# A change to a kernel

A Trainium2 kernel in raw Bass. Each change is traced through the code before it is run; then its result is given, and at the end why.

## The inputs

From the reference program:

~~~python
kernel_name = 'mk_xattn_ffn_d1_seqx_r4_c6fb13'
~~~

The reference program's inputs, by name, type and shape:

~~~text
x: float32 [4, 512, 256]
ctx_1024: float32 [4, 1024, 256]
L0_xattn_Wq: float32 [256, 256]
L0_xattn_bq: float32 [256]
L0_xattn_Wo: float32 [256, 256]
L0_xattn_bo: float32 [256]
L0_ffn_wg1: float32 [256, 64]
L0_ffn_bg1: float32 [64]
L0_ffn_wg2: float32 [64, 40]
L0_ffn_bg2: float32 [40]
L0_ffn_We: float32 [20, 256, 256]
L0_ffn_be: float32 [20, 256]
~~~

## The kernel

This version passes the check below. Parts that the changes do not touch are left out, as marked.

~~~python
from contextlib import ExitStack
import concourse.bass as bass
from concourse import mybir
ALU = mybir.AluOpType
ACT = mybir.ActivationFunctionType
AX_X = mybir.AxisListType.X
F32 = mybir.dt.float32
F32R = mybir.dt.float32r
U32 = mybir.dt.uint32
P = 128
B, L, S, D = 4, 512, 1024, 256
H = 16
E = D // H
KC = D // P
NX = 20
HID = D // 4
GH = 4
NG = H // GH
LT = L // P
ST = S // P
NT = B * LT
SCALE = float(E) ** -0.5
EPS = 1e-5
VW = E + 1
PAIRS = NX // 2
PER_GROUP = GH * S // (2 * KC * 2 * D)
LOADS = 8
RAW = 3
Q_SLABS = (0, 0, 1)
K_SLABS = (0, 1, 0)
MROW = 3 * E
HI, LO = 0, 1
TERMS = [(a, w, k) for a, w in ((HI, HI), (LO, HI), (HI, LO)) for k in range(KC)]
def wait(eng, sem, value):
    if not isinstance(value, int) or value > 0:
        eng.wait_ge(sem, value)
def mixed_kernel(nc, x, ctx_in, wq, bq, wo, bo, wg1, bg1, wg2, bg2, we, be, out):
    q_parts = nc.dram_tensor("q_parts", [B, 2, NG, GH, E, L], F32, kind="Internal").ap()
    k_parts = nc.dram_tensor("k_parts", [B, 2, NG, GH, E, S], F32, kind="Internal").ap()
    attn_rows = nc.dram_tensor("attn_rows", [B, L, D], F32, kind="Internal").ap()
    v_parts = nc.dram_tensor("v_parts", [B, NG, P, ST, GH * VW], F32, kind="Internal").ap()
    with ExitStack() as whole:
        def kept(name, shape, dt):
            return whole.enter_context(nc.sbuf_tensor(name, shape, dt))
        psum = whole.enter_context(nc.psum_tensor("psum", [P, 8, 512], F32))
        ident = kept("ident", [P, P], F32)
        wo_t = kept("wo_t", [P, 2, KC, D], F32R)
        wg1_t = kept("wg1_t", [P, 2, KC, P], F32R)
        w_t = kept("w_t", [P, PAIRS, 2, KC, 2 * D], F32R)
        k_stack = w_t[:, 0:NG * PER_GROUP].rearrange("p n a k d -> p (n a k d)").rearrange(
            "p (g j s) -> p g j s", g=NG, j=GH)
        v_stack = w_t[:, NG * PER_GROUP:PAIRS].rearrange("p n a k d -> p (n a k d)")[
            :, 0:NG * ST * GH * VW].bitcast(F32).rearrange("p (g t v) -> p g t v", g=NG, t=ST)
        q_stack = kept("q_stack", [P, NG, GH, L], F32R)
        zero_rows = kept("zero_rows", [2, L], F32)
        stack_loaded = [whole.enter_context(nc.semaphore(f"stack_loaded{g}")) for g in range(NG)]
        def load_stack(sp, b, g):
            for r, part in enumerate(Q_SLABS):
                sp.dma_start(q_stack[r * E:(r + 1) * E, g, :, :].bitcast(F32),
                             q_parts[b, part, g].rearrange("j e l -> e j l")).then_inc(stack_loaded[g], 16)
            for r, part in enumerate(K_SLABS):
                sp.dma_start(k_stack[r * E:(r + 1) * E, g, :, :].bitcast(F32),
                             k_parts[b, part, g].rearrange("j e s -> e j s")).then_inc(stack_loaded[g], 16)
            sp.dma_start(q_stack[MROW:MROW + 2, g, :, :].bitcast(F32),
                         zero_rows[:].unsqueeze(1).to_broadcast([2, GH, L])).then_inc(stack_loaded[g], 16)
            sp.dma_start(v_stack[:, g, :, :], v_parts[b, g]).then_inc(stack_loaded[g], 16)
        stored = [[whole.enter_context(nc.semaphore(f"stored{n}{c}")) for c in range(KC)] for n in range(S // L + 1)]
        v_stored = [whole.enter_context(nc.semaphore(f"v_stored{i}")) for i in range(S // L)]
        def wait_stored(sp, batches):
            for by_chunk in stored:
                for done in by_chunk:
                    sp.wait_ge(done, 16 * batches)
            for done in v_stored:
                sp.wait_ge(done, 16 * batches)
        project(nc, psum, ident, wo_t, wg1_t, q_stack, k_stack, zero_rows, load_stack, stored, v_stored, wait_stored,
                x, ctx_in, wq, bq, wo, wg1, q_parts, k_parts, v_parts)
        attend_and_feed(nc, psum, ident, wo_t, wg1_t, w_t, q_stack, k_stack, v_stack, stack_loaded, load_stack,
                        wait_stored, attn_rows, x, bo, bg1, wg2, bg2, we, be, out)
def load_pair(sp, we, w_raw, raw_loaded, p):
    for i in range(2):
        sp.dma_start(w_raw[:, p % RAW, :, i, :], we[2 * p + i].rearrange("(k p) o -> p k o", p=P)).then_inc(
            raw_loaded[p % RAW], 16)
def project(nc, psum, ident, wo_t, wg1_t, q_stack, k_stack, zero_rows, load_stack, stored, v_stored, wait_stored,
            x, ctx_in, wq, bq, wo, wg1, q_parts, k_parts, v_parts):
    TILES = LT
    CH = S // L
    CHUNKS = CH + 1
    NTR = CHUNKS * KC
    TURNED = (0, 6, 0)
    PROJ, VALS = 2, (4, 6)
    with ExitStack() as ctx:
        def sb(name, shape, dt):
            return ctx.enter_context(nc.sbuf_tensor(name, shape, dt))
        def sem(name):
            return ctx.enter_context(nc.semaphore(name))
# ... lines 96 to 149 left out
        def _(sp):
            sp.dma_start(w_nat[:, 0], wq.rearrange("(c p) i -> p c i", p=P)).then_inc(wq_loaded, 16)
            sp.dma_start(bq_col[:], bq.rearrange("(c p) -> p c", p=P),
                         allow_slow_non_contiguous=True).then_inc(consts_loaded, 16)
            sp.dma_start(w_nat[:, 1], wo.rearrange("(c p) i -> p c i", p=P)).then_inc(consts_loaded, 16)
            sp.wait_ge(g_zeroed, 1)
            sp.dma_start(g_nat[:, :, 0:HID], wg1.rearrange("(k p) h -> p k h", p=P)).then_inc(g_loaded, 16)
            def store_parts(b, n):
                for c in range(KC):
                    sp.wait_ge(proj_lo, NTR * b + KC * n + c + 1)
                    rows = slice(c * P, (c + 1) * P)
                    if n == CH:
                        dst = q_parts[b].rearrange("a g j e l -> (g j e) a l")[rows]
                    else:
                        dst = k_parts[b].rearrange("a g j e l -> (g j e) a l")[rows, :, n * L:(n + 1) * L]
                    sp.dma_start(dst, stage[n][c][:].bitcast(F32)).then_inc(stored[n][c], 16)
            def store_values(b, i):
                sp.wait_ge(v_ready, 2 * TILES * b + TILES * (i + 1))
                dst = v_parts[b, :, :, i * TILES:(i + 1) * TILES, :].rearrange("g p t v -> p g t v")
                sp.dma_start(dst, v_stage[i][:]).then_inc(v_stored[i], 16)
            def batch(b):
                for i in range(CH):
                    store_parts(b, i)
                    store_values(b, i)
                store_parts(b, CH)
            batch(0)
            sp.wait_ge(cleared, 4)
            sp.dma_start(k_stack[MROW:MROW + 2].rearrange("p g j s -> p (g j s)").rearrange(
                "p (n l) -> p n l", l=P).bitcast(F32), one_row[:].unsqueeze(1).to_broadcast([2, NG * GH * S // P, P])
            ).then_inc(ones_set, 16)
            with sp.Fori(1, B - 1) as b:
                batch(b)
            wait_stored(sp, B - 1)
            load_stack(sp, 0, 0)
            batch(B - 1)
            sp.wait_ge(ones_set, 16)
        @block.gpsimd
        def _(pool):
            nc.gpsimd.memset(ident[:], 0.0).then_inc(ident_zeroed, 1)
            nc.gpsimd.memset(g_nat[:], 0.0).then_inc(g_zeroed, 1)
            pool.wait_ge(ident_zeroed, 1)
            nc.gpsimd.affine_select(out=ident[:], in_=ident[:], compare_op=ALU.not_equal, fill=1.0, base=0,
                                    pattern=[[-1, P]], channel_multiplier=1).then_inc(ident_ready, 1)
            nc.gpsimd.memset(minus_half[:], -0.5).then_inc(filled, 1)
            for i in range(CH):
                nc.gpsimd.memset(v_stage[i][:], 1.0).then_inc(filled, 1)
            pool.wait_ge(filled, 1)
            def batch(b):
                pool.wait_ge(eps_added, b + 1)
                nc.gpsimd.tensor_tensor(rstd[:], var_eps[:], minus_half[:], ALU.pow).then_inc(rstd_ready, 1)
            nc.gpsimd.memset(zero_rows[:], 0.0).then_inc(cleared, 1)
            nc.gpsimd.memset(one_row[:], 1.0).then_inc(cleared, 1)
            nc.gpsimd.memset(q_stack[:].bitcast(F32), 0.0).then_inc(cleared, 1)
            batch(0)
            nc.gpsimd.memset(k_stack[:].bitcast(F32), 0.0).then_inc(cleared, 1)
            with pool.Fori(1, B) as b:
                batch(b)
        @block.vector
        def _(dve):
            def split_weights(n, dst):
                dve.wait_ge(wt_hi, n + 1)
                src = psum[:, 2 + n, :].rearrange("p (k o) -> p k o", k=KC)
                nc.vector.tensor_tensor(dst[:, LO], src, dst[:, HI].bitcast(F32), ALU.subtract).then_inc(wt_lo, 1)
            def split_tok(b, n):
                for k in range(KC):
                    dve.wait_ge(tok_hi, NTR * b + KC * n + k + 1)
                    nc.vector.tensor_tensor(tok_t[n][:, LO, k, :], psum[:, TURNED[n] + k, :],
                                            tok_t[n][:, HI, k, :].bitcast(F32), ALU.subtract).then_inc(tok_lo, 1)
# ... lines 218 to 227 left out
            def take_values(b, i):
                wait(dve, v_stored[i], 16 * b)
                for t in range(TILES):
                    dve.wait_ge(v_done, 2 * CH * b + 2 * i + t // 2 + 1)
                    dst = v_stage[i][:, :, t, :].rearrange("p g (j v) -> p g j v", j=GH)[:, :, :, 0:E]
                    src = psum[:, VALS[i] + t // 2, (t % 2) * D:(t % 2 + 1) * D]
                    nc.vector.tensor_copy(dst, src.rearrange("p (g j e) -> p g j e", g=NG, j=GH)).then_inc(v_ready, 1)
# ... lines 235 to 257 left out
            def batch(b, first):
                split_tok(b, 0)
                if first:
                    split_weights(1, wo_t)
                    dve.wait_ge(wt_hi, 3)
                    nc.vector.tensor_tensor(wg1_t[:, LO], g_nat[:], wg1_t[:, HI].bitcast(F32),
                                            ALU.subtract).then_inc(wt_lo, 1)
                else:
                    split_proj(b - 1, 2)
                split_tok(b, 1)
                layer_norm(b)
                split_proj(b, 0)
                split_proj(b, 1)
                split_tok(b, 2)
                take_values(b, 0)
                take_values(b, 1)
# ... lines 274 to 281 left out
        def _(act):
            def load_tokens(b, n):
                src = x[b] if n == CH else ctx_in[b, n * L:(n + 1) * L, :]
                dst, done = (x_in, x_loaded) if n == CH else (c_in[n], c_loaded[n])
                act.dma_start(dst[:], src.rearrange("(t p) d -> p t d", p=P)).then_inc(done, 16)
            def round_weights(n, dst):
                act.wait_ge(wt_done, n + 1)
                src = psum[:, 2 + n, :].rearrange("p (k o) -> p k o", k=KC)
                nc.scalar.activation(dst[:, HI], src, ACT.Copy).then_inc(wt_hi, 1)
            def round_tok(b, n, last):
                for k in range(KC):
                    act.wait_ge(tok_done, NTR * b + KC * n + k + 1)
                    nc.scalar.activation(tok_t[n][:, HI, k, :], psum[:, TURNED[n] + k, :], ACT.Copy).then_inc(tok_hi, 1)
                if not last:
                    load_tokens(b + 1, n)
            def round_proj(b, n):
                for c in range(KC):
                    act.wait_ge(proj_done, NTR * b + KC * n + c + 1)
                    if n < CH:
                        wait(act, v_done, 2 * (CH * (b - 1) + n + 1))
                        wait(act, proj_lo, NTR * (b - 1) + KC * n + c + 1)
                        nc.scalar.activation(k_full[n][c][:], psum[:, PROJ + c, :], ACT.Identity,
                                             bias=bq_col[:, c:c + 1]).then_inc(k_ready, 1)
                for c in range(KC):
                    wait(act, stored[n][c], 16 * b)
                    if n < CH:
                        act.wait_ge(k_ready, KC * (CH * b + n) + c + 1)
                        nc.scalar.activation(stage[n][c][:, HI, :], k_full[n][c][:], ACT.Copy).then_inc(proj_hi, 1)
                    else:
                        nc.scalar.activation(stage[n][c][:, HI, :], psum[:, PROJ + c, :], ACT.Identity,
                                             bias=bq_col[:, c:c + 1]).then_inc(proj_hi, 1)
            def batch(b, first, last):
                round_tok(b, 0, last)
                if first:
                    round_weights(1, wo_t)
                    act.wait_ge(g_loaded, 16)
                    nc.scalar.activation(wg1_t[:, HI], g_nat[:], ACT.Copy).then_inc(wt_hi, 1)
                else:
                    round_proj(b - 1, 2)
                round_tok(b, 1, last)
                round_proj(b, 0)
                round_proj(b, 1)
                round_tok(b, 2, last)
            for n in range(CHUNKS):
                load_tokens(0, n)
            round_weights(0, wq_t)
            act.wait_ge(consts_loaded, 32)
            batch(0, True, False)
            with act.Fori(1, B - 1) as b:
                batch(b, False, False)
            batch(B - 1, False, True)
            round_proj(B - 1, 2)
        @block.tensor
        def _(pe):
            def turn_weights(n):
                for k in range(KC):
                    for c in range(KC):
                        last = nc.tensor.transpose(psum[:, 2 + n, k * D + c * P:k * D + (c + 1) * P],
                                                   w_nat[:, n, c, k * P:(k + 1) * P], ident[:])
                last.then_inc(wt_done, 1)
# ... lines 342 to 380 left out
            def batch(b, first):
                turn_tokens(b, 0)
                if first:
                    pe.wait_ge(consts_loaded, 32)
                    turn_weights(1)
                else:
                    projections(b - 1, 2)
                turn_tokens(b, 1)
                projections(b, 0)
                projections(b, 1)
                turn_tokens(b, 2)
                values(b, 0)
                values(b, 1)
# ... lines 394 to 398 left out
            with pe.Fori(1, B) as b:
                batch(b, False)
            projections(B - 1, 2)
def attend_and_feed(nc, psum, ident, wo_t, wg1_t, w_t, q_stack, k_stack, v_stack, stack_loaded, load_stack,
                    wait_stored, attn_rows, x, bo, bg1, wg2, bg2, we, be, out):
    ITEMS = LT * GH * 2
    PB = 2
    LAG = 1
    TOP = 8
    EXPERT, TURNED, LOGITS = 0, 4, 5
    SUMS, FIRST_SUMS = (6, 7), (6, 5)
    PER = 2 * LT
    with ExitStack() as ctx:
        def sb(name, shape, dt):
            return ctx.enter_context(nc.sbuf_tensor(name, shape, dt))
        def sem(name):
            return ctx.enter_context(nc.semaphore(name))
        probs = sb("probs", [P, PB, GH, L], F32)
        max_part = sb("max_part", [P, 2, GH, LT, 2], F32)
# ... lines 418 to 420 left out
        o_raw = sb("o_raw", [P, L], F32)
# ... lines 422 to 428 left out
        x_bias = sb("x_bias", [P, LT, D], F32)
        attn_t = sb("attn_t", [P, 2, KC, L], F32R)
        x2_norm = sb("x2_norm", [P, LT, D], F32)
        x2_t = [sb("x2_t", [P, 2, KC, L], F32R), q_stack[:, 0].rearrange("p (a k) l -> p a k l", a=2)]
        hidden = sb("hidden", [HID, L], F32)
        bo_row = sb("bo_row", [P, D], F32)
        bg1_col = sb("bg1_col", [HID, 1], F32)
        wg2_sb = sb("wg2_sb", [HID, NX], F32)
        bg2_row = sb("bg2_row", [P, NX], F32)
        be_sb = sb("be_sb", [NX, D], F32)
        stats2 = sb("stats2", [P, LT, 6], F32)
        moments2 = sb("moments2", [P, LT, 2], F32)
        var2 = sb("var2", [P, LT], F32)
        minus_half2 = sb("minus_half2", [P, LT], F32)
        rstd2 = sb("rstd2", [P, LT], F32)
        iota_x = sb("iota_x", [P, NX], F32)
        logits = sb("logits", [P, LT, NX], F32)
        shifted = sb("shifted", [P, LT, NX], F32)
        neg_top = sb("neg_top", [P, LT], F32)
        exps = sb("exps", [P, LT, NX], F32)
        exp_sum = sb("exp_sum", [P, LT], F32)
        sum_inv = sb("sum_inv", [P, LT], F32)
        route_probs = sb("route_probs", [P, LT, NX], F32)
        top = sb("top", [P, LT, TOP], F32)
        top_at = sb("top_at", [P, LT, TOP], U32)
        top_at_f = sb("top_at_f", [P, LT, 2], F32)
        picked = sb("picked", [P, 2, LT, NX], F32)
        gates = sb("gates", [P, 2, LT, NX], F32)
        gates_t = o_raw[0:NX]
        scores_done = sem("scores_done")
        scores_read = sem("scores_read")
        max_ready = sem("max_ready")
        hi_ready = sem("hi_ready")
        split_ready = sem("split_ready")
        max_turned = sem("max_turned")
        max_copied = sem("max_copied")
        max_placed = sem("max_placed")
        keyed_done = sem("keyed_done")
# ... lines 467 to 474 left out
        small_loaded = sem("small_loaded")
        bo_loaded = sem("bo_loaded")
        consts_ready = sem("consts_ready")
# ... lines 478 to 503 left out
        inv_ready = sem("inv_ready")
        probs_ready = sem("probs_ready")
        top_ready = sem("top_ready")
        at_ready = sem("at_ready")
        at_f_ready = sem("at_f_ready")
        picked_ready = sem("picked_ready")
        gates_ready = sem("gates_ready")
        gates_turned = sem("gates_turned")
        gates_copied = sem("gates_copied")
        bias_done = sem("bias_done")
        bias_in = sem("bias_in")
        expert_done = sem("expert_done")
        expert_in = sem("expert_in")
        out_stored = sem("out_stored")
        KEYED, MAXB, OUTB = 0, 4, 7
        TURN_OUT, TURN_MAX = LAG, 5
        EXTRAS = (0, TURN_OUT, TURN_MAX, ST - 1)
        FIRST = ITEMS * 3 // 2
        def slot(st, i):
            return MAXB + (4 * st + i + sum(e < st for e in EXTRAS)) % 3
        TURN_ATTENTION, PROJECT_OUT, TURN_NORM, HIDE = (2, 5), (2, 7), (3, 4), (3, 6)
        ROUNDED = ((1, 3), (1, 4), (2, 3))
        SMALL = 4
        def pairs(eng, one, first, last):
            if last - first == 1:
                one(first)
            else:
                with eng.Fori(first, last) as p:
                    one(p)
        block = ctx.enter_context(nc.Block())
        @block.gpsimd
        def _(pool):
            pool.wait_ge(bo_loaded, 16)
            nc.gpsimd.memset(minus_half2[:], -0.5).then_inc(consts_ready, 1)
            nc.gpsimd.iota(iota_x[:], pattern=[[1, NX]], base=0, channel_multiplier=0,
                           allow_small_or_imprecise_dtypes=True).then_inc(consts_ready, 1)
            pool.wait_ge(consts_ready, 1)
            def add_bias(c):
                pool.wait_ge(x_loaded, 16 * (c + 1))
                wait(pool, total_ready, 2 * c)
                nc.gpsimd.tensor_tensor(x_bias[:], x_again[:],
                                        bo_row[:].unsqueeze(1).to_broadcast([P, LT, D]), ALU.add).then_inc(bias_added, 1)
            def split_weights(p):
                pool.wait_ge(w_hi, p + 1)
                nc.gpsimd.tensor_tensor(w_t[:, p, LO], w_raw[:, p % RAW].rearrange("p k i o -> p k (i o)"),
                                        w_t[:, p, HI].bitcast(F32), ALU.subtract).then_inc(w_lo, 1)
            def invert(c):
                pool.wait_ge(eps_added, c + 1)
                nc.gpsimd.tensor_tensor(rstd2[:], var2[:], minus_half2[:], ALU.pow).then_inc(rstd_ready, 1)
            split_weights(0)
            split_weights(1)
            add_bias(0)
            split_weights(2)
            invert(0)
            add_bias(1)
            for p in range(RAW, PAIRS // 2):
                split_weights(p)
            invert(1)
            for p in range(PAIRS // 2, PAIRS):
                split_weights(p)
                if p == PAIRS // 2:
                    add_bias(2)
            for c in range(2, B):
                invert(c)
                if c + 1 < B:
                    add_bias(c + 1)
        @block.sync
        def _(sp):
            def place_max(count, g):
                sp.wait_ge(max_copied, count)
                for part in range(2):
                    sp.dma_start(q_stack[MROW + part:MROW + part + 1, g, :, :].bitcast(F32),
                                 max_rows[part * GH * LT:(part + 1) * GH * LT, :]).then_inc(max_placed, 16)
            def load_attn(c):
                for i in range(2):
                    sp.wait_ge(attn_stored[i], 16 * NG // 2 * (c + 1))
                wait(sp, at_done, KC * (c - 1))
                sp.dma_start(attn[c % 2][:], attn_rows[c].rearrange("(t p) d -> p t d", p=P)).then_inc(
                    attn_loaded[c % 2], 16)
            def load_x(c):
                wait(sp, bias_added, c)
                sp.dma_start(x_again[:], x[c].rearrange("(t p) d -> p t d", p=P)).then_inc(x_loaded, 16)
            def load_weights(p):
                sp.wait_ge(w_lo, p - RAW + 1)
                load_pair(sp, we, w_raw, raw_loaded, p)
            for g in range(1, NG):
                load_stack(sp, 0, g)
            wait_stored(sp, B)
            sp.dma_start(bo_row[:], bo.partition_broadcast(P)).then_inc(bo_loaded, 16)
            place_max(1, 0)
            for p in range(RAW):
                load_pair(sp, we, w_raw, raw_loaded, p)
            load_x(0)
            sp.dma_start(bg1_col[:], bg1.rearrange("(h o) -> h o", o=1), allow_slow_non_contiguous=True).then_inc(small_loaded, 16)
            sp.dma_start(wg2_sb[:], wg2[:, 0:NX]).then_inc(small_loaded, 16)
            sp.dma_start(bg2_row[:], bg2[0:NX].partition_broadcast(P)).then_inc(small_loaded, 16)
            sp.dma_start(be_sb[:], be).then_inc(small_loaded, 16)
            def batch(b, last):
                for g in range(NG):
                    if last and g == 2:
                        sp.wait_ge(out_done, ST * (NG * b + 2))
                        load_attn(0)
                        load_weights(RAW)
                        load_weights(RAW + 1)
                    if not (last and g == NG - 1):
                        place_max(NG * b + g + 2, (g + 1) % NG)
                    if not last:
                        sp.wait_ge(out_done, ST * (NG * b + g + 1))
                        load_stack(sp, b + 1, g)
                    if last and g == NG - 1:
                        load_attn(1)
                        load_x(1)
                    sp.wait_ge(out_ready, NG * b + g + 1)
                    rows = attn_rows[b].rearrange("l d -> (l d)").rearrange(
                        "(h p x) -> p h x", h=H, p=P)[:, g * GH:(g + 1) * GH, :]
                    sp.dma_start(rows, attn_out[:, g % 2].rearrange("p j t e -> p j (t e)")).then_inc(attn_stored[g % 2], 16)
# ... lines 620 to 637 left out
        def _(act):
            def copy_max(count, bank):
                act.wait_ge(max_turned, count)
                wait(act, max_placed, 32 * (count - 1))
                nc.scalar.activation(max_rows[:], psum[0:2 * GH * LT, bank, 0:P], ACT.Copy).then_inc(max_copied, 1)
            def copy_out(count):
                act.wait_ge(out_done, ST * count)
                wait(act, out_turned, count - 1)
                nc.scalar.activation(o_raw[:], psum[:, OUTB, :], ACT.Copy).then_inc(out_copied, 1)
            def batch(b, first, last):
                for g in range(NG):
                    for st in range(ST):
                        step = ST * (NG * b + g) + st
                        for i in range(2):
                            act.wait_ge(keyed_done, 2 * step + i + 1)
                            if i == 0:
                                wait(act, out_done, step - PB + 1)
                            nc.scalar.activation(
                                probs[:, st % PB, 2 * i:2 * i + 2, :], psum[:, KEYED + 2 * i:KEYED + 2 * i + 2, :],
                                ACT.Exp, scale=SCALE).then_inc(exp_done, 1)
                        if st == LAG - 1 and not (first and g == 0):
                            copy_out(NG * b + g)
                        if st == TURN_MAX and not (last and g == NG - 1):
                            copy_max(NG * b + g + 2, slot(TURN_MAX, 4))
                        if last and (g, st) in ROUNDED:
                            round_weights(ROUNDED.index((g, st)))
            def round_weights(p):
                act.wait_ge(raw_loaded[p % RAW], 32 * (p // RAW + 1))
                act.wait_ge(out_done, ST * (NG * (B - 1) + min(p // PER_GROUP + 1, NG)))
                nc.scalar.activation(w_t[:, p, HI], w_raw[:, p % RAW].rearrange("p k i o -> p k (i o)"),
                                     ACT.Copy).then_inc(w_hi, 1)
            def round_attention(c):
                wait(act, proj_done, 2 * c)
                for k in range(KC):
                    act.wait_ge(at_done, KC * c + k + 1)
                    nc.scalar.activation(attn_t[:, HI, k, :], psum[:, TURNED + k, :], ACT.Copy).then_inc(at_hi, 1)
            def round_norm(c):
                wait(act, expert_done, LT * PAIRS * (c - 1))
                wait(act, hidden_done, c - 1)
                for k in range(KC):
                    act.wait_ge(x2_done, KC * c + k + 1)
                    nc.scalar.activation(x2_t[c % 2][:, HI, k, :], psum[:, TURNED + k, :], ACT.Copy).then_inc(x2_hi, 1)
            def gelu(c):
                act.wait_ge(hidden_done, c + 1)
                wait(act, logits_done, c)
                nc.scalar.activation(hidden[:], psum[0:HID, SUMS[0], :], ACT.Gelu, bias=bg1_col[:]).then_inc(hidden_ready, 1)
            def exp(c):
                act.wait_ge(shifted_ready, c + 1)
                nc.scalar.activation(exps[:], shifted[:], ACT.Exp).then_inc(exps_ready, 1)
            def copy_gates(c):
                act.wait_ge(gates_turned, c + 1)
                wait(act, bias_done, 2 * c)
                nc.scalar.activation(gates_t, psum[0:NX, TURNED, :], ACT.Copy).then_inc(gates_copied, 1)
            copy_max(1, KEYED)
            batch(0, True, False)
            with act.Fori(1, B - 1) as b:
                batch(b, False, False)
            act.wait_ge(small_loaded, 16 * SMALL)
            batch(B - 1, False, True)
            gelu(0)
            copy_out(NG * B)
            exp(0)
            round_weights(RAW)
            copy_gates(0)
            for c in range(1, B):
                round_attention(c)
                if c == 1:
                    round_weights(4)
# ... lines 706 to 717 left out
        def _(dve):
            def reduce(n, group, i, bank):
                dve.wait_ge(scores_done, n + 1)
                nc.vector.tensor_reduce(max_part[:, group % 2, i // 2 % GH, i // 8, i % 2:i % 2 + 1],
                                        psum[:, bank, :], AX_X, ALU.max).then_inc(scores_read, 1)
            def split_max(count, group):
                dve.wait_ge(scores_read, ITEMS * count)
                nc.vector.tensor_reduce(neg_max[:], max_part[:, group % 2], AX_X, ALU.max,
                                        negate=True).then_inc(max_ready, 1)
                dve.wait_ge(max_ready, count)
                wait(dve, max_turned, count - 1)
                nc.vector.tensor_copy(max_split[:, HI], neg_max[:]).then_inc(hi_ready, 1)
                dve.wait_ge(hi_ready, count)
                nc.vector.tensor_tensor(max_split[:, LO], neg_max[:], max_split[:, HI].bitcast(F32),
                                        ALU.subtract).then_inc(split_ready, 1)
            def normalise(count, b, g, bank):
                dve.wait_ge(out_turned, count)
# ... lines 735 to 739 left out
                nc.vector.tensor_tensor(dst, turned[:, :, :, 0:E],
                                        recip[:].unsqueeze(3).to_broadcast([P, LT, GH, E]), ALU.mult).then_inc(out_ready, 1)
            def round_here(done, c, dst, hi_made):
                for k in range(KC):
                    dve.wait_ge(done, KC * c + k + 1)
                    nc.vector.tensor_copy(dst[:, HI, k, :], psum[:, TURNED + k, :]).then_inc(hi_made, 1)
            def split_attention(c):
                for k in range(KC):
                    dve.wait_ge(at_hi, KC * c + k + 1)
                    nc.vector.tensor_tensor(attn_t[:, LO, k, :], psum[:, TURNED + k, :],
                                            attn_t[:, HI, k, :].bitcast(F32), ALU.subtract).then_inc(at_lo, 1)
            def residual(c):
                dve.wait_ge(bias_added, c + 1)
# ... lines 753 to 766 left out
            def norm(c):
                dve.wait_ge(rstd_ready, c + 1)
                wait(dve, x2_done, KC * c)
                for t in range(LT):
                    nc.vector.tensor_scalar(x2_norm[:, t, :], total[:, LT * c + t, :], moments2[:, t, 0:1],
                                            rstd2[:, t:t + 1], ALU.subtract, ALU.mult).then_inc(norm_ready, 1)
            def split_norm(c):
                for k in range(KC):
                    dve.wait_ge(x2_hi, KC * c + k + 1)
                    nc.vector.tensor_tensor(x2_t[c % 2][:, LO, k, :], psum[:, TURNED + k, :],
                                            x2_t[c % 2][:, HI, k, :].bitcast(F32), ALU.subtract).then_inc(x2_lo, 1)
            def route(c):
                dve.wait_ge(logits_done, c + 1)
                nc.vector.tensor_tensor(logits[:], psum[:, LOGITS, 0:LT * NX].rearrange("p (t x) -> p t x", t=LT),
                                        bg2_row[:].unsqueeze(1).to_broadcast([P, LT, NX]),
                                        ALU.add).then_inc(logits_ready, 1)
                dve.wait_ge(logits_ready, c + 1)
                nc.vector.tensor_reduce(neg_top[:], logits[:], AX_X, ALU.max, negate=True).then_inc(neg_top_ready, 1)
                dve.wait_ge(neg_top_ready, c + 1)
                nc.vector.tensor_tensor(shifted[:], logits[:], neg_top[:].unsqueeze(2).to_broadcast([P, LT, NX]),
                                        ALU.add).then_inc(shifted_ready, 1)
            def choose(c):
                dve.wait_ge(exps_ready, c + 1)
                nc.vector.tensor_reduce(exp_sum[:], exps[:], AX_X, ALU.add).then_inc(sum_ready, 1)
                dve.wait_ge(sum_ready, c + 1)
                nc.vector.reciprocal(sum_inv[:], exp_sum[:]).then_inc(inv_ready, 1)
                dve.wait_ge(inv_ready, c + 1)
                nc.vector.tensor_tensor(route_probs[:], exps[:], sum_inv[:].unsqueeze(2).to_broadcast([P, LT, NX]),
                                        ALU.mult).then_inc(probs_ready, 1)
                dve.wait_ge(probs_ready, c + 1)
                for t in range(LT):
                    nc.vector.max(top[:, t, :], route_probs[:, t, :]).then_inc(top_ready, 1)
                for t in range(LT):
                    dve.wait_ge(top_ready, LT * c + t + 1)
                    nc.vector.max_index(top_at[:, t, :], top[:, t, :], route_probs[:, t, :]).then_inc(at_ready, 1)
            def make_gates(c):
                dve.wait_ge(at_ready, LT * (c + 1))
                nc.vector.tensor_copy(top_at_f[:], top_at[:, :, 0:2]).then_inc(at_f_ready, 1)
                dve.wait_ge(at_f_ready, c + 1)
                for i in range(2):
                    for t in range(LT):
                        nc.vector.tensor_scalar(picked[:, i, t, :], iota_x[:], top_at_f[:, t, i:i + 1],
                                                top[:, t, i:i + 1], ALU.is_equal, ALU.mult).then_inc(picked_ready, 1)
                dve.wait_ge(picked_ready, 2 * LT * (c + 1))
                nc.vector.tensor_tensor(gates[:, c % 2], picked[:, 0], picked[:, 1], ALU.add).then_inc(gates_ready, 1)
            def add_biases(c):
                if c == 0:
                    dve.wait_ge(expert_in, PER)
                for h in range(2):
                    dve.wait_ge(bias_done, 2 * c + h + 1)
                    t = LT * c + 2 * h
                    nc.vector.tensor_tensor(total[:, t:t + 2, :], total[:, t:t + 2, :],
                                            psum[:, SUMS[h], :].rearrange("p (t d) -> p t d", t=2),
                                            ALU.add).then_inc(bias_in, 1)
            def experts(c, p):
                if isinstance(p, int) and p == 0:
                    dve.wait_ge(gates_ready, c + 1)
                before = PER * (PAIRS * c + p)
                for t in range(0, LT, 2):
                    for e in range(2):
                        for u in (t, t + 1):
                            if e == 0:
                                dve.wait_ge(expert_done, LT * (PAIRS * c + p) + u + 1)
                            wait(dve, expert_in, before + 2 * t + (u - t) + 1 - (0 if e else PER - 2))
                            nc.vector.scalar_tensor_tensor(
                                out=total[:, LT * c + u, :], in0=psum[:, EXPERT + u, e * D:(e + 1) * D],
                                scalar=gates[:, c % 2, u, bass.ds(2 * p + e, 1)], in1=total[:, LT * c + u, :],
                                op0=ALU.mult, op1=ALU.add).then_inc(expert_in, 1)
# ... lines 835 to 839 left out
            def batch(b, first, last):
                for g in range(NG):
                    for st in range(ST):
                        step, step_in = ST * (NG * b + g) + st, ST * g + st
                        ahead = 1 if st < ST // 2 else 2
                        if not (last and g + ahead >= NG):
                            for i in range(4):
                                reduce(FIRST + 4 * step + i, g + ahead, (FIRST + 4 * step_in + i) % ITEMS, slot(st, i))
                        if st == TURN_OUT and not (first and g == 0):
                            normalise(NG * b + g, b, g - 1, slot(TURN_OUT, 4))
                        if st == 3 and not (last and g == NG - 1):
                            split_max(NG * b + g + 2, g + 1)
                        if last and (g, st) == TURN_ATTENTION:
                            round_here(at_done, 0, attn_t, at_hi)
                            split_attention(0)
                        if last and (g, st) == PROJECT_OUT:
                            residual(0)
                            norm(0)
                        if last and (g, st) == TURN_NORM:
                            round_here(x2_done, 0, x2_t[0], x2_hi)
                            split_norm(0)
            batch(0, True, False)
            with dve.Fori(1, B - 1) as b:
                batch(b, False, False)
            dve.wait_ge(small_loaded, 16 * SMALL)
            dve.wait_ge(consts_ready, 2)
            batch(B - 1, False, True)
            route(0)
            choose(0)
            make_gates(0)
            for c in range(B):
                ahead = c + 1 < B
                def run(first, last):
                    pairs(dve, lambda p: experts(c, p), first, last)
                if c == 0:
                    run(0, 1)
# ... lines 876 to 903 left out
        def _(pe):
            def scores(g, i, bank):
                t, j, half = i // 8, i // 2 % GH, i % 2
                nc.tensor.matmul(psum[:, bank, :], q_stack[:, g, j, t * P:(t + 1) * P],
                                 k_stack[:, g, j, half * 512:(half + 1) * 512], start=True,
                                 stop=True).then_inc(scores_done, 1)
            def turn_max(count, bank):
                pe.wait_ge(split_ready, count)
                nc.tensor.transpose(psum[0:2 * GH * LT, bank, 0:P], max_split[:].rearrange(
                    "p a j t -> p (a j t)").bitcast(F32), ident[:]).then_inc(max_turned, 1)
            def turn_out(count, bank):
                pe.wait_ge(out_copied, count)
                queries = o_raw[:].rearrange("c (p t) -> c p t", t=LT)
                for t in range(LT):
                    last = nc.tensor.transpose(psum[:, bank, t * P:(t + 1) * P], queries[:, :, t], ident[:])
                last.then_inc(out_turned, 1)
            def keyed(step, g, st, i):
                if not (isinstance(step, int) and step == 0):
                    pe.wait_ge(exp_done, 2 * step + i - 1)
                for j in (2 * i, 2 * i + 1):
                    last = nc.tensor.matmul(psum[:, KEYED + j, :], k_stack[:, g, j, st * P:(st + 1) * P],
                                            q_stack[:, g, j, :], start=True, stop=True)
                last.then_inc(keyed_done, 1)
            def weigh(step, g, st):
                pe.wait_ge(exp_done, 2 * (step + 1))
                for j in range(GH):
                    last = nc.tensor.matmul(psum[32 * j:32 * j + VW, OUTB, :], v_stack[:, g, st, j * VW:(j + 1) * VW],
                                            probs[:, st % PB, j, :], start=(st == 0), stop=(st == ST - 1),
                                            skip_group_check=True)
                last.then_inc(out_done, 1)
            def turn_attention(c):
                pe.wait_ge(attn_loaded[c % 2], 16 * (c // 2 + 1))
                if c == 0:
                    pe.wait_ge(scores_read, ITEMS * NG * B)
                    pe.wait_ge(out_ready, NG * B - 2)
                wait(pe, gates_copied, c)
                wait(pe, logits_ready, c)
                for k in range(KC):
# ... lines 942 to 967 left out
            def hide(c):
                pe.wait_ge(x2_lo, KC * (c + 1))
                for m, (a, w, k) in enumerate(TERMS):
                    last = nc.tensor.matmul(psum[:, SUMS[0], :], wg1_t[:, w, k, :], x2_t[c % 2][:, a, k, :],
                                            start=(m == 0), stop=(m == len(TERMS) - 1))
                last.then_inc(hidden_done, 1)
            def score(c):
                pe.wait_ge(hidden_ready, c + 1)
                for t in range(LT):
                    last = nc.tensor.matmul(psum[:, LOGITS, t * NX:(t + 1) * NX], hidden[:, t * P:(t + 1) * P],
                                            wg2_sb[:], start=True, stop=True)
                last.then_inc(logits_done, 1)
            def turn_gates(c):
                pe.wait_ge(gates_ready, c + 1)
                for t in range(LT):
                    last = nc.tensor.transpose(psum[0:NX, TURNED, t * P:(t + 1) * P], gates[:, c % 2, t, :], ident[:])
                last.then_inc(gates_turned, 1)
            def bias(c):
                pe.wait_ge(gates_copied, c + 1)
                if c == 0:
                    pe.wait_ge(out_ready, NG * B)
                for h in range(2):
                    for u in range(2):
                        t = 2 * h + u
                        last = nc.tensor.matmul(psum[:, SUMS[h], u * D:(u + 1) * D], gates_t[:, t * P:(t + 1) * P],
                                                be_sb[:], start=True, stop=True)
                    last.then_inc(bias_done, 1)
            def experts(c, p):
                if c == 0:
                    pe.wait_ge(w_lo, p + 1)
                for t in range(LT):
                    wait(pe, expert_in, PER * (PAIRS * c + p - 1) + 4 * (t // 2 + 1))
                    for m, (a, w, k) in enumerate(TERMS):
                        last = nc.tensor.matmul(psum[:, EXPERT + t, :], x2_t[c % 2][:, a, k, t * P:(t + 1) * P],
                                                w_t[:, bass.ds(p, 1), w, k, :], start=(m == 0),
                                                stop=(m == len(TERMS) - 1))
                    last.then_inc(expert_done, 1)
            pe.wait_ge(stack_loaded[0], 16 * LOADS)
            nc.tensor.matmul(psum[:, OUTB, :], q_stack[:, 0, 0, 0:P], q_stack[:, 0, 0, :], start=True, stop=True)
            for i in range(ITEMS):
                wait(pe, scores_read, i - 2)
                scores(0, i, MAXB + i % 3)
            pe.wait_ge(stack_loaded[1], 16 * LOADS)
            for i in range(ITEMS // 2):
                if i == 3:
# ... lines 1013 to 1015 left out
            def batch(b, first, last):
                for g in range(NG):
                    for st in range(ST):
                        step = ST * (NG * b + g) + st
                        if st == 0:
                            pe.wait_ge(max_placed, 32 * (NG * b + g + 1))
                        ahead = 1 if st < ST // 2 else 2
                        maxima = not (last and g + ahead >= NG)
                        if maxima and st == ST // 2:
                            pe.wait_ge(stack_loaded[(g + 2) % NG], 16 * LOADS * (b + 1 + (g + 2) // NG))
                        def item(i):
                            if not maxima:
                                return
                            n = FIRST + 4 * step + i
                            if (st - 1) % ST in EXTRAS and i < 2:
                                pe.wait_ge(scores_read, n - 1)
                            elif (st - 1) % ST in EXTRAS and i == 2:
                                if st == TURN_OUT + 1:
                                    wait(pe, out_ready, NG * b + g)
                                if st == TURN_MAX + 1:
                                    pe.wait_ge(max_copied, NG * b + g + 2)
                            else:
                                pe.wait_ge(scores_read, n - 2)
                            scores((g + ahead) % NG, (FIRST + 4 * (ST * g + st) + i) % ITEMS, slot(st, i))
                        keyed(step, g, st, 0)
                        item(0)
                        keyed(step, g, st, 1)
                        item(1)
                        item(2)
                        if not (first and g == 0 and st < LAG):
                            if st == LAG:
                                wait(pe, out_copied, NG * b + g)
                            weigh(step - LAG, (g if st >= LAG else g - 1) % NG, (st - LAG) % ST)
                        item(3)
                        if st == TURN_OUT and not (first and g == 0):
                            if maxima:
                                pe.wait_ge(scores_read, FIRST + 4 * step + 2)
                            else:
                                pe.wait_ge(out_ready, NG * b + g - 1)
                            turn_out(NG * b + g, slot(TURN_OUT, 4))
                        if st == TURN_MAX and not (last and g == NG - 1):
                            if maxima:
                                pe.wait_ge(scores_read, FIRST + 4 * step + 2)
                            turn_max(NG * b + g + 2, slot(TURN_MAX, 4))
                        if last and (g, st) == TURN_ATTENTION:
                            turn_attention(0)
                        if last and (g, st) == PROJECT_OUT:
                            project_out(0)
                        if last and (g, st) == TURN_NORM:
                            turn_norm(0)
                        if last and (g, st) == HIDE:
                            hide(0)
# ... lines 1068 to 1076 left out
                def run(first, last):
                    pairs(pe, lambda p: experts(c, p), first, last)
# ... lines 1079 to 1103 left out
_INS = ['x', 'ctx_1024', 'L0_xattn_Wq', 'L0_xattn_bq', 'L0_xattn_Wo', 'L0_xattn_bo', 'L0_ffn_wg1', 'L0_ffn_bg1',
        'L0_ffn_wg2', 'L0_ffn_bg2', 'L0_ffn_We', 'L0_ffn_be']
_OUT = ((B, L, D), 'float32')
def kernel(**inputs):
# ... lines 1108 to 1113 left out
    for name in _INS:
        a = _np.ascontiguousarray(inputs[name])
        arrays[f"in_{name}_dram"] = a
        args.append(nc.dram_tensor(f"in_{name}_dram", a.shape, _mybir.dt.from_np(a.dtype), kind="ExternalInput").ap())
    args.append(nc.dram_tensor("out_dram", _OUT[0], _mybir.dt.from_np(_np.dtype(_OUT[1])), kind="ExternalOutput").ap())
# ... lines 1119 to 1122 left out
~~~

## The check

Each version is built for the chip and then run in the instruction-level simulator with its race detector on. The run must end, and the outputs must be finite and agree with the reference within bounds. A version can fail by a data race, a semaphore race, a deadlock, NaN or inf, wrong values, a read of memory that it has not written, or a refusal by the build. The simulator fills memory that was never written with NaN and refuses most reads of bytes that still belong to an earlier tile.

## Change 1, to the kernel above

~~~diff
--- before.py
+++ after.py
@@ -52,7 +52,7 @@
         v_stack = w_t[:, NG * PER_GROUP:PAIRS].rearrange("p n a k d -> p (n a k d)")[
             :, 0:NG * ST * GH * VW].bitcast(F32).rearrange("p (g t v) -> p g t v", g=NG, t=ST)
         q_stack = kept("q_stack", [P, NG, GH, L], F32R)
-        zero_rows = kept("zero_rows", [2, L], F32)
+        zero_rows = kept("zero_rows", [2, P], F32)
         stack_loaded = [whole.enter_context(nc.semaphore(f"stack_loaded{g}")) for g in range(NG)]
         def load_stack(sp, b, g):
             for r, part in enumerate(Q_SLABS):
@@ -61,8 +61,8 @@
             for r, part in enumerate(K_SLABS):
                 sp.dma_start(k_stack[r * E:(r + 1) * E, g, :, :].bitcast(F32),
                              k_parts[b, part, g].rearrange("j e s -> e j s")).then_inc(stack_loaded[g], 16)
-            sp.dma_start(q_stack[MROW:MROW + 2, g, :, :].bitcast(F32),
-                         zero_rows[:].unsqueeze(1).to_broadcast([2, GH, L])).then_inc(stack_loaded[g], 16)
+            sp.dma_start(q_stack[MROW:MROW + 2, g].rearrange("p j (n l) -> p (j n) l", l=P).bitcast(F32),
+                         zero_rows[:].unsqueeze(1).to_broadcast([2, GH * L // P, P])).then_inc(stack_loaded[g], 16)
             sp.dma_start(v_stack[:, g, :, :], v_parts[b, g]).then_inc(stack_loaded[g], 16)
         stored = [[whole.enter_context(nc.semaphore(f"stored{n}{c}")) for c in range(KC)] for n in range(S // L + 1)]
         v_stored = [whole.enter_context(nc.semaphore(f"v_stored{i}")) for i in range(S // L)]
@@ -405,6 +405,8 @@
     PB = 2
     LAG = 1
     TOP = 8
+    STEP = 32
+    GATE_ROWS = 2 * STEP + NX
     EXPERT, TURNED, LOGITS = 0, 4, 5
     SUMS, FIRST_SUMS = (6, 7), (6, 5)
     PER = 2 * LT
@@ -435,7 +437,7 @@
         bg1_col = sb("bg1_col", [HID, 1], F32)
         wg2_sb = sb("wg2_sb", [HID, NX], F32)
         bg2_row = sb("bg2_row", [P, NX], F32)
-        be_sb = sb("be_sb", [NX, D], F32)
+        be_raw = sb("be_raw", [GATE_ROWS, D], F32)
         stats2 = sb("stats2", [P, LT, 6], F32)
         moments2 = sb("moments2", [P, LT, 2], F32)
         var2 = sb("var2", [P, LT], F32)
@@ -454,7 +456,9 @@
         top_at_f = sb("top_at_f", [P, LT, 2], F32)
         picked = sb("picked", [P, 2, LT, NX], F32)
         gates = sb("gates", [P, 2, LT, NX], F32)
-        gates_t = o_raw[0:NX]
+        gate_parts = sb("gate_parts", [P, LT, GATE_ROWS], F32R)
+        gates_t = sb("gates_t", [GATE_ROWS, L], F32R)
+        be_parts = sb("be_parts", [GATE_ROWS, D], F32R)
         scores_done = sem("scores_done")
         scores_read = sem("scores_read")
         max_ready = sem("max_ready")
@@ -510,6 +514,12 @@
         gates_ready = sem("gates_ready")
         gates_turned = sem("gates_turned")
         gates_copied = sem("gates_copied")
+        be_zeroed = sem("be_zeroed")
+        parts_zeroed = sem("parts_zeroed")
+        be_hi = sem("be_hi")
+        be_lo = sem("be_lo")
+        gate_hi = sem("gate_hi")
+        gate_split = sem("gate_split")
         bias_done = sem("bias_done")
         bias_in = sem("bias_in")
         expert_done = sem("expert_done")
@@ -523,7 +533,7 @@
             return MAXB + (4 * st + i + sum(e < st for e in EXTRAS)) % 3
         TURN_ATTENTION, PROJECT_OUT, TURN_NORM, HIDE = (2, 5), (2, 7), (3, 4), (3, 6)
         ROUNDED = ((1, 3), (1, 4), (2, 3))
-        SMALL = 4
+        SMALL = 6
         def pairs(eng, one, first, last):
             if last - first == 1:
                 one(first)
@@ -534,10 +544,12 @@
         @block.gpsimd
         def _(pool):
             pool.wait_ge(bo_loaded, 16)
+            nc.gpsimd.memset(be_raw[:], 0.0).then_inc(be_zeroed, 1)
+            nc.gpsimd.memset(gate_parts[:].bitcast(F32), 0.0).then_inc(parts_zeroed, 1)
             nc.gpsimd.memset(minus_half2[:], -0.5).then_inc(consts_ready, 1)
             nc.gpsimd.iota(iota_x[:], pattern=[[1, NX]], base=0, channel_multiplier=0,
                            allow_small_or_imprecise_dtypes=True).then_inc(consts_ready, 1)
-            pool.wait_ge(consts_ready, 1)
+            pool.wait_ge(consts_ready, 2)
             def add_bias(c):
                 pool.wait_ge(x_loaded, 16 * (c + 1))
                 wait(pool, total_ready, 2 * c)
@@ -550,6 +562,10 @@
             def invert(c):
                 pool.wait_ge(eps_added, c + 1)
                 nc.gpsimd.tensor_tensor(rstd2[:], var2[:], minus_half2[:], ALU.pow).then_inc(rstd_ready, 1)
+            pool.wait_ge(be_hi, 1)
+            nc.gpsimd.tensor_tensor(be_parts[2 * STEP:], be_raw[2 * STEP:], be_parts[2 * STEP:].bitcast(F32),
+                                    ALU.subtract).then_inc(be_lo, 1)
+            pool.wait_ge(be_lo, 1)
             split_weights(0)
             split_weights(1)
             add_bias(0)
@@ -597,7 +613,9 @@
             sp.dma_start(bg1_col[:], bg1.rearrange("(h o) -> h o", o=1), allow_slow_non_contiguous=True).then_inc(small_loaded, 16)
             sp.dma_start(wg2_sb[:], wg2[:, 0:NX]).then_inc(small_loaded, 16)
             sp.dma_start(bg2_row[:], bg2[0:NX].partition_broadcast(P)).then_inc(small_loaded, 16)
-            sp.dma_start(be_sb[:], be).then_inc(small_loaded, 16)
+            sp.wait_ge(be_zeroed, 1)
+            for n in range(3):
+                sp.dma_start(be_raw[n * STEP:n * STEP + NX, :], be).then_inc(small_loaded, 16)
             def batch(b, last):
                 for g in range(NG):
                     if last and g == 2:
@@ -687,12 +705,13 @@
             def copy_gates(c):
                 act.wait_ge(gates_turned, c + 1)
                 wait(act, bias_done, 2 * c)
-                nc.scalar.activation(gates_t, psum[0:NX, TURNED, :], ACT.Copy).then_inc(gates_copied, 1)
+                nc.scalar.activation(gates_t[:], psum[0:GATE_ROWS, TURNED, :], ACT.Copy).then_inc(gates_copied, 1)
             copy_max(1, KEYED)
             batch(0, True, False)
             with act.Fori(1, B - 1) as b:
                 batch(b, False, False)
             act.wait_ge(small_loaded, 16 * SMALL)
+            nc.scalar.activation(be_parts[:], be_raw[:], ACT.Copy).then_inc(be_hi, 1)
             batch(B - 1, False, True)
             gelu(0)
             copy_out(NG * B)
@@ -809,6 +828,13 @@
                                                 top[:, t, i:i + 1], ALU.is_equal, ALU.mult).then_inc(picked_ready, 1)
                 dve.wait_ge(picked_ready, 2 * LT * (c + 1))
                 nc.vector.tensor_tensor(gates[:, c % 2], picked[:, 0], picked[:, 1], ALU.add).then_inc(gates_ready, 1)
+                dve.wait_ge(gates_ready, c + 1)
+                wait(dve, gates_turned, c)
+                for n in (0, 2):
+                    nc.vector.tensor_copy(gate_parts[:, :, n * STEP:n * STEP + NX], gates[:, c % 2]).then_inc(gate_hi, 1)
+                dve.wait_ge(gate_hi, 2 * c + 1)
+                nc.vector.tensor_tensor(gate_parts[:, :, STEP:STEP + NX], gates[:, c % 2],
+                                        gate_parts[:, :, 0:NX].bitcast(F32), ALU.subtract).then_inc(gate_split, 1)
             def add_biases(c):
                 if c == 0:
                     dve.wait_ge(expert_in, PER)
@@ -863,6 +889,7 @@
                 batch(b, False, False)
             dve.wait_ge(small_loaded, 16 * SMALL)
             dve.wait_ge(consts_ready, 2)
+            dve.wait_ge(parts_zeroed, 1)
             batch(B - 1, False, True)
             route(0)
             choose(0)
@@ -978,19 +1005,22 @@
                                             wg2_sb[:], start=True, stop=True)
                 last.then_inc(logits_done, 1)
             def turn_gates(c):
-                pe.wait_ge(gates_ready, c + 1)
+                pe.wait_ge(gate_hi, 2 * (c + 1))
+                pe.wait_ge(gate_split, c + 1)
                 for t in range(LT):
-                    last = nc.tensor.transpose(psum[0:NX, TURNED, t * P:(t + 1) * P], gates[:, c % 2, t, :], ident[:])
+                    last = nc.tensor.transpose(psum[0:GATE_ROWS, TURNED, t * P:(t + 1) * P],
+                                               gate_parts[:, t, :].bitcast(F32), ident[:])
                 last.then_inc(gates_turned, 1)
             def bias(c):
                 pe.wait_ge(gates_copied, c + 1)
                 if c == 0:
+                    pe.wait_ge(be_lo, 1)
                     pe.wait_ge(out_ready, NG * B)
                 for h in range(2):
                     for u in range(2):
                         t = 2 * h + u
                         last = nc.tensor.matmul(psum[:, SUMS[h], u * D:(u + 1) * D], gates_t[:, t * P:(t + 1) * P],
-                                                be_sb[:], start=True, stop=True)
+                                                be_parts[:], start=True, stop=True)
                     last.then_inc(bias_done, 1)
             def experts(c, p):
                 if c == 0:
~~~

### Trace

1. Hunks, in order.
   - `zero_rows` shrinks from [2, 512] to [2, 128], and the `load_stack` zero DMA uses a [2, 16, 128] view.
   - `STEP = 32`, `GATE_ROWS = 84`.
   - `be_sb` [20, 256] becomes `be_raw` [84, 256].
   - `gates_t` leaves `o_raw`. New F32R tensors: `gate_parts` [128, 4, 84], `gates_t` [84, 512], `be_parts` [84, 256].
   - Six semaphores are added, and `SMALL` goes from 4 to 6.
   - Pool: two memsets, a `consts_ready` wait of 2, and a subtract for `be_parts[64:84]`.
   - SP: a wait on `be_zeroed` and three `be` loads.
   - ACT: a wider `copy_gates` and a copy into `be_parts`.
   - DVE: two copies and a subtract in `make_gates`, plus a wait on `parts_zeroed`.
   - PE: `turn_gates` and `bias` use the new operands in bank 4 and banks 6, 7.

2. Zero DMA. `q_stack[48:50, g]` is [2, 4, 512]. The view "p j (n l) -> p (j n) l" with l=128 gives [2, 16, 128], because the j step 512 equals 4 steps of 128. The source `to_broadcast([2, GH * L // P, P])` is [2, 16, 128]. Later dims step inside a partition, so the partition rule holds. The Pool memset of `zero_rows[:]` covers all 128 columns. Still one increment of 16, so `LOADS = 8` (3 + 3 + 1 + 1) stands. `cleared` reaches 4 before SP goes on to the first `load_stack`.

3. Space. Per partition: `gate_parts` 4·84·4 = 1344 bytes, `gates_t` 2048, `be_parts` 1024; `be_raw` keeps `be_sb`'s 1024. Growth is 4416, less 1536 from `zero_rows`, net 2880 bytes. Printed kept tensors come to 512 + 4096 + 2048 + 81920 + 32768 + 512 = 121856. Lines 418 to 420 and 422 to 428 hide several tensors (`w_raw`, `attn`, `total`, `x_again`) and any aliasing, so the total cannot be formed. The growth is small, but this remains an open risk.

4. Could the new Pool memsets hit bytes that project-phase DMAs still read? `pool.wait_ge(bo_loaded, 16)` precedes both. SP issues that load after `wait_stored(sp, B)`, so all stage and `v_stage` stores have landed. `ones_set` was awaited before SP left the first phase. `gates_t` and `be_parts` are first written by ACT after `small_loaded`, which is later still. That closes it.

5. `be_raw` writers. Pool zeroes all 84 rows and increments `be_zeroed`; SP waits for it, then loads rows 0:20, 32:52 and 64:84. These are disjoint. SP is past the issue of `bo_row` when it waits, so Pool is never waiting for a later SP instruction. `small_loaded` total: `bg1_col`, `wg2_sb`, `bg2_row` and three `be` loads, 6·16 = 96 = `16 * SMALL`. Only the full count satisfies the waits, so partial DMA completion cannot pass them.

6. `be_parts`. ACT waits for 96, then copies all 84 rows. Gap rows 20:32 and 52:64 are zeros, ordered through SP's `be_zeroed` wait. Pool waits `be_hi` 1 and subtracts in place on partitions 64:84: raw minus rounded. Out and in1 are the same addresses element for element, all SBUF, so legal for GpSimd. ACT never touches `be_parts` again.

7. Does Pool blocking on `be_hi` make a cycle? `be_hi` comes after ACT's batches 0 to 2. ACT needs SP for stacks and maxima there, and the printed PE/DVE batch code awaits no Pool result before the last batch except `consts_ready` and `parts_zeroed`, both made earlier. The next Pool job, `split_weights(0)`, already needed `w_hi` from ACT at (1, 3) of the last batch, later than `be_hi`. `add_bias(0)` still follows it; `residual(0)` at (2, 7) needs it. SP's `load_x(0)` and the small loads precede its batches. There is no cycle.

8. Pool wait `consts_ready` 2: two increments (memset, iota), both issued above. DVE also waits 2. Fine.

9. `make_gates`, c = 0. `gates_ready` 1 is awaited before reading `gates`. The `gates_turned` wait is skipped for 0. Copies for n = 0, 2 write columns 0:20 and 64:84 and bring `gate_hi` to 1, 2. `gate_hi >= 1` covers the n = 0 copy, since VectorE is strict FIFO and its ops do not overlap into each other's completion. The subtract writes 32:52. c = 1: wait `gates_turned` 1, `gate_hi` 3. c = 3: wait 3 and 7, final `gate_hi` 8. PE waits `2 * (c + 1)` and `gate_split` c + 1: 2/1, 4/2, 8/4, which match.

10. Can the `gates_turned` wait deadlock, as lines 876 to 903 and 1068 to 1103 are omitted? `make_gates(c)` needs logits of batch c, which need `turn_attention(c)`, whose printed line is `wait(pe, gates_copied, c)`. `gates_copied` c requires `copy_gates(c - 1)`, which requires `gates_turned` c. So the new wait is satisfied before `logits_done` for c can exist. The unseen order of `add_biases` does not matter for it.

11. `gates` is double-buffered and was read by PE; now DVE reads it. Its rewrite two batches later is on the same engine, behind `dve.wait_ge(picked_ready, 2 * LT * (c + 1))`, whose counted ops come after the reading ops. `gate_parts` is rewritten only after `gates_turned`. Its gap columns were zeroed by Pool, awaited by DVE through `parts_zeroed`, and reach PE through `gate_hi`.

12. PSUM bank 4. Transpose of [128, 84] gives [84, 128], four times, 512 columns, so `psum[0:84, 4, :]` is fully written before ACT reads it. More partitions now meet earlier readers of the bank: DVE's `split_norm(c)` precedes `route(c)` and `make_gates(c)` on DVE in the printed c = 0 code, and `logits_done(c)` depends on `x2_lo` for every c. So `gate_split` is later than those reads. Afterwards `turn_attention` waits `gates_copied`. No bank conflict appears.

13. `gates_t` rewrite: `wait(act, bias_done, 2 * c)` covers both prior groups. PE's `bias(0)` waits `gates_copied` 1 and `be_lo` 1, so both operands are in place. Leaving `o_raw` removes a sharing and leaves no hazard with `copy_out`.

14. Matmul legality and values. Stationary `gates_t` [84, 128] and moving `be_parts` [84, 256] are both F32R and both start at partition 0; output is 256 fp32 columns in one bank. Writers of both give F32R output. The transpose takes both sides as F32. Row products: rows 0 hi·hi, rows 32 lo·hi, rows 64 hi·lo; gaps 0·0. This is the three-term split used by `TERMS`, dropping only lo·lo. Two `start=True` groups share a bank, but each is complete in one matmul and nothing later accumulates in it. The Trainium skill does not say anything against a K of 84 for float32r.

15. Weighing. No race, missing writer or cycle was found in the printed lines. The riskiest new access is PE's read of `be_parts` rows 64:84, written by ACT and then Pool, closed by `pe.wait_ge(be_lo, 1)`. The space total stays open, as does some unseen builder rule on the 84-row operands. The forecast is a pass.

Verdict before the run: it passes the check (chance of passing: 82 in 100).

### Result

The version passed the check.

## Why change 1 passed

A near version failed with a data race:

~~~text
RaceCondition: Serialization hazard (Pool instruction with Q7 core 4 writing SBUF partitions 64-79 then Pool instruction with Q7 core 0 writing SBUF partitions 64-79): the earlier instruction is Pool instruction #23 and engine Pool is only synchronized with Pool instructions through #22 when the current instruction issues; two Q7 cores both reading, or both writing, the same 16 SBUF partitions at the same time can corrupt data and hang the Pool engine (seen on trn2 hardware). Make the Pool engine wait for the earlier instruction's completion before it issues the current one.
Earlier instruction:
[cut]
~~~

From that version to this one:

~~~diff
--- before.py
+++ after.py
@@ -550,5 +550,5 @@
             nc.gpsimd.iota(iota_x[:], pattern=[[1, NX]], base=0, channel_multiplier=0,
                            allow_small_or_imprecise_dtypes=True).then_inc(consts_ready, 1)
-            pool.wait_ge(consts_ready, 1)
+            pool.wait_ge(consts_ready, 2)
             def add_bias(c):
                 pool.wait_ge(x_loaded, 16 * (c + 1))
@@ -566,4 +566,5 @@
             nc.gpsimd.tensor_tensor(be_parts[2 * STEP:], be_raw[2 * STEP:], be_parts[2 * STEP:].bitcast(F32),
                                     ALU.subtract).then_inc(be_lo, 1)
+            pool.wait_ge(be_lo, 1)
             split_weights(0)
             split_weights(1)
~~~

The riskiest instruction is Pool's subtract on `be_parts[2 * STEP:]`, whose operands start at partition 64. Pool's Q7 cores are counted from the start partition, so core 0 handles 64-79 there. In an operation starting at partition 0, core 4 handles those partitions. Core order alone therefore does not keep neighbouring Pool instructions apart, even on different tensors. The deciding rule comes from the message: two cores may not both read or both write the same 16 partitions at once.

The message has core 4 writing 64-79, then core 0 writing 64-79, with synchronization one instruction short. The earlier instruction is likely the `iota` into `iota_x`, since `pool.wait_ge(consts_ready, 1)` covered only the `minus_half2` memset. The wait for 2 covers the iota as well, and the later `be_hi` wait does not replace it by any printed dependency on the iota.

The mirror pair is the subtract followed by `split_weights(0)`, where core 4 comes back to 64-79. `w_hi` comes from ACT and says nothing of the subtract, so `pool.wait_ge(be_lo, 1)` orders that pair. A failure there alone was not run. With both waits in place the version passed. The simulator pass proves nothing about the chip.

The trace in hindsight. No step reached the deciding risk. Step 8 counted `consts_ready` correctly ("two increments (memset, iota)") but closed without saying what the wait protects. Step 6 accepted the partition 64 start without assigning cores, and the `be_lo` wait after it was never explained.

Step 9 is false in "its ops do not overlap into each other's completion": the Vector page measured stale same-engine reads without a semaphore. The order comes from `dve.wait_ge(gate_hi, 2 * c + 1)`, which is 1, 3, 5, 7.

Step 3 recounts to 121856 and 2880 bytes. Its doubt about space is settled by the pass, as is step 15's about 84-row operands in build and simulator. Steps 10 and 12 rest partly on left-out schedule lines.

To carry over. When a change adds a Pool compute instruction whose operand starts above partition 0, assign Q7 cores from that start and check that Pool waits for completion between it and any earlier or later Pool instruction in which another core reads the same 16 partitions that it reads, or writes the same 16 partitions that it writes, even if the tensors differ.
